# A change to a kernel

A Trainium2 kernel in raw Bass. Each change is traced through the code before it is run; then its result is given, and at the end why.

## The inputs

From the reference program:

~~~python
kernel_name = 'mk_xattn_ffn_d1_seqx_r8_6e47cb'
~~~

The reference program's inputs, by name, type and shape:

~~~text
x: float32 [4, 256, 128]
ctx_1024: float32 [4, 512, 128]
L0_xattn_cos: float32 [512, 32]
L0_xattn_sin: float32 [512, 32]
L0_xattn_ln_lat_g: float32 [128]
L0_xattn_ln_lat_b: float32 [128]
L0_xattn_ln_ctx_g: float32 [128]
L0_xattn_ln_ctx_b: float32 [128]
L0_xattn_Wq: float32 [128, 1024]
L0_xattn_Wkv: float32 [128, 2048]
L0_xattn_Wo: float32 [1024, 128]
L0_xattn_bo: float32 [128]
L0_ffn_gamma1: float32 [128]
L0_ffn_Wq: float32 [128, 128]
L0_ffn_bq: float32 [128]
L0_ffn_Wdown: float32 [128, 64]
L0_ffn_bdown: float32 [64]
L0_ffn_Wup: float32 [64, 256]
L0_ffn_bup: float32 [256]
L0_ffn_Wo: float32 [128, 128]
L0_ffn_bo: float32 [128]
L0_ffn_gamma2: float32 [128]
L0_ffn_Wg: float32 [128, 8]
L0_ffn_bg: float32 [8]
L0_ffn_We: float32 [8, 128, 128]
~~~

## The kernel

This version passes the check below. Parts that the changes do not touch are left out, as marked.

~~~python
import concourse.bass as bass
from concourse import mybir
from contextlib import ExitStack
fp32 = mybir.dt.float32
fp32r = mybir.dt.float32r
ALU = mybir.AluOpType
ACT = mybir.ActivationFunctionType
AX = mybir.AxisListType.X
NB = 4
NT = 256
NS = 512
D = 128
H = 16
DH = 64
HALF = DH // 2
INNER = H * DH
PAIRS = H // 2
NPAIR = NB * PAIRS
TT = NT // 128
SC = NS // 128
# ... lines 21 to 30 left out
KV_AHEAD = 2
KEYS_AHEAD = 3
# ... lines 33 to 41 left out
AFTER = NPAIR + 1
# ... lines 43 to 81 left out
    "mean_square": [(11, 1)],
    "sum_experts_0": [(16, 0)],
    "sum_experts_1a": [(16, 1)],
    "sum_experts_1b": [(17, 0)],
# ... lines 86 to 93 stand in the diff
        return (slot, place) == (NPAIR - 2, 1)
    last = NPAIR if step.startswith("weigh_1") else NPAIR - 1
    if b >= LAST - 1 and slot > last:
        return False
    return b < LAST and places[-1 if b == LAST - 1 else 0] == (slot - PAIRS * (b + 1), place)
def side_step(slot, pos):
    for b in range(NB):
# ... lines 101 to 104 left out
        if name and (b < LAST - 1 or slot < NPAIR):
# ... lines 106 to 110 left out
FIRST_BANKS = {("cos_T", 0): 3, ("sin_T", 0): 2, ("lat_T", 0): 3}
# ... lines 112 to 114 left out
    for slot in range(-KEYS_AHEAD, AFTER + 1):
# ... lines 116 to 128 left out
def value_units(slot):
# ... lines 130 to 132 left out
    if p >= PAIRS - 2 and b + 1 < NB:
        first = 8 * (b + 1) + 2 * (p - (PAIRS - 2))
        return [first, first + 1]
    if 1 <= p <= 4 and 0 <= b < NB:
# ... lines 137 to 140 left out
def queries_ahead(slot):
    return 1 <= slot <= NPAIR - KEYS_AHEAD - 1 and not (side_step(slot - 1, "b") or side_step(slot - 1, "c")
                                                       or value_units(slot - 1))
def after_outputs(slot):
    step = side_step(slot, "a")
    return step is not None and step[0] == "norm0"
def projections():
    units = []
# ... lines 149 to 155 stand in the diff
                units.append(("values", n))
    return units
PROJECTIONS = projections()
PLACE = {unit: i for i, unit in enumerate(PROJECTIONS)}
def xattn_ffn(nc, x, ctx, cos, sin, ln_lat_g, ln_lat_b, ln_ctx_g, ln_ctx_b, Wq, Wkv, Wo, bo,
              gamma1, f_Wq, f_bq, f_Wdown, f_bdown, f_Wup, f_bup, f_Wo, f_bo, gamma2, f_Wg, f_bg, f_We, out):
    es = ExitStack()
    with es:
# ... lines 164 to 167 left out
        def sem(name):
            return es.enter_context(nc.semaphore(name))
        x_in = sb("x_in", [128, NB * TT, D])
        ctx_in = sb("ctx_in", [128, 2, SC, D])
        cos_in = sb("cos_in", [128, SC, HALF])
        sin_in = sb("sin_in", [128, SC, HALF])
        prod = sb("prod", [128, TT, G * G * GD])
        wk_in, wv_in = (prod[:, 0, i * INNER:(i + 1) * INNER] for i in range(2))
        wq_in = prod[:, 1, 0:INNER]
        cosT = sb("cosT", [128, NS])
        sinT = sb("sinT", [128, NS])
# ... lines 179 to 186 left out
        ident = sb("ident", [128, 128])
        sign = sb("sign", [128, 1])
        sum_rows = sb("sum_rows", [128, 56])
        spread = sb("spread", [128, PAIRS, 128], fp32r)
        wkA = sb("wkA", [128, 2, INNER], fp32r)
        wqS = sb("wqS", [128, 2, INNER], fp32r)
        wvS = sb("wvS", [128, 2, INNER], fp32r)
# ... lines 194 to 208 left out
        l_stat = sb("l_stat", [128, TT, 6])
        l_mv = sb("l_mv", [128, TT, 2])
        l_rstd = sb("l_rstd", [128, TT])
        lat_2 = sb("lat_2", [128, TT, D])
        ctxT_f = sb("ctxT_f", [128, NS])
        latT_f = sb("latT_f", [128, NT])
        ctxT = sb("ctxT", [128, 2, 2, NS], fp32r)
        latT = sb("latT", [128, 2, NT], fp32r)
        kcos = sb("kcos", [128, 2, NS])
        ksin = sb("ksin", [128, 2, NS])
        kswap = sb("kswap", [128, 2, NS])
        krot = sb("krot", [128, 2, NS])
# ... lines 221 to 225 left out
        spread_f = u[:, :, 0:128]
# ... lines 227 to 230 left out
        odd = sb("odd", [128, 1])
# ... lines 232 to 259 left out
        pj_k = [pb(f"pj_k{i}") for i in range(2)]
        pv_bank = pb("pv")
        sum_bank = pb("sums")
# ... lines 263 to 267 left out
        side_banks = [pb("side")] + sc_bank + [own_bank] + pj_k + [pv_bank, sum_bank]
        ld = {n: sem(f"ld_{n}") for n in ("wk", "trig", "x", "wv", "wq", "bias", "wo", "ffn")}
        ld_ctx = [sem(f"ld_ctx{b}") for b in range(NB)]
        ld_vec = [sem(f"ld_vec{i}") for i in range(6)]
        s_const = sem("s_const")
# ... lines 273 to 275 left out
        s_wqhi = sem("s_wqhi")
        s_wvhi = sem("s_wvhi")
        s_wk = sem("s_wk")
        s_wq = sem("s_wq")
        s_wv = sem("s_wv")
        s_spread = sem("s_spread")
        s_kv_columns = sem("s_kv_columns")
        s_cstat = sem("s_cstat")
        s_crstd = sem("s_crstd")
        s_ctxn = sem("s_ctxn")
        s_lstat = sem("s_lstat")
# ... lines 287 to 292 stand in the diff
        s_kproj = sem("s_kproj")
        s_kmul = sem("s_kmul")
        s_kswap = [sem(f"s_kswap{i}") for i in range(2)]
        s_krot = sem("s_krot")
        s_khi = sem("s_khi")
        s_klo = sem("s_klo")
        s_qproj = sem("s_qproj")
# ... lines 300 to 307 left out
        s_pv = sem("s_pv")
        s_sum = sem("s_sum")
        s_u = sem("s_u")
# ... lines 311 to 358 left out
        def f(ap):
            return ap.bitcast(fp32)
# ... lines 361 to 364 left out
        def taken(name, b):
            k, n = SIDE[name, b]
            return s_side_free[k], n + 1
        def outputs_bank(j):
            return sc_bank[0] if j == NPAIR - 1 else pv_bank
        def value_bank(n):
            return first_value_banks[n] if value_units_at_first(n) else pj_k[PLACE["values", n] % 2]
# ... lines 372 to 378 stand in the diff
            return att_bank if in_bank(b, t) else att[:, :, :]
        def second_queries(b, t):
            if (b, t) == (LAST, 1):
                return side_banks[SIDE["query/1", LAST][0]][:, 0:D]
            return q2_bank if in_bank(b, t) else q2[:, :]
        @block.sync
        def _(sp):
# ... lines 386 to 388 left out
            def load_ctx(b):
                if b >= 2:
                    sp.wait_ge(s_ctxn, b - 1)
                sp.dma_start(ctx_in[:, b % 2, :, :], ctx_v[:, SC * b:SC * b + SC, :]).then_inc(ld_ctx[b], 16)
# ... lines 393 to 397 left out
            sp.dma_start(wk_in, Wkv[:, 0:INNER]).then_inc(ld["wk"], 16)
            load_vec((0, 1))
            sp.dma_start(x_in[:, 0:TT, :], x_v[:, 0:TT, :]).then_inc(ld["x"], 16)
            sp.dma_start(wq_in, Wq).then_inc(ld["wq"], 16)
            sp.dma_start(wv_in, Wkv[:, INNER:2 * INNER]).then_inc(ld["wv"], 16)
            load_vec((2, 3, 4, 5))
            load_ctx(1)
            sp.dma_start(x_in[:, TT:NB * TT, :], x_v[:, TT:NB * TT, :]).then_inc(ld_tokens, 16)
            def swap_halves(j):
                sp.wait_ge(s_kmul, 2 * j + 1)
                if j >= 2:
                    sp.wait_ge(s_krot, j - 1)
                for r in range(4):
                    to, at = HALF * r, HALF * (r ^ 1)
                    if j or r < 2:
                        sp.dma_start(kswap[to:to + HALF, j % 2, :], ksin[at:at + HALF, j % 2, :])\
                            .then_inc(s_kswap[j % 2], 16)
            later = []
            for dst, src, name in (
                     (wo[:, :, :], Wo.rearrange("(g p) n -> p g n", p=128), "wo"), (fwq[:, :], f_Wq, "ffn"),
                     (fwdown[:, :], f_Wdown, "ffn"), (fwup[:, :], f_Wup, "ffn"), (fwo[:, :], f_Wo, "ffn"),
                     (fwg[:, :], f_Wg, "ffn"), (fwe[:, :, :], f_We.rearrange("e d f -> d e f"), "ffn"),
                     (bdown_c[:, :], f_bdown.rearrange("(p a) -> p a", a=1), "bias")):
                later.append((dst, src, name))
# ... lines 422 to 431 stand in the diff
                    sp.wait_ge(t_y[0], 1)
                    sp.dma_start(out_v[LAST, :, 0, :], x_in[:, TT * LAST, :]).then_inc(s_out, 16)
                sp.wait_ge(s_y, TT * (b + 1))
                sp.dma_start(out_v[b], x_in[:, TT * b:TT * b + TT, :]).then_inc(s_out, 16)
            sp.wait_ge(s_out, 16 * (LAST + TT))
        @block.tensor
        def _(pe):
# ... lines 439 to 442 left out
            def bank_free(kind, n):
                if PLACE[kind, n] < 2:
                    return
                kind, n = PROJECTIONS[PLACE[kind, n] - 2]
                if kind == "keys":
                    pe.wait_ge(s_kmul, 2 * n + 2)
                elif kind == "queries":
                    pe.wait_ge(s_qlo, n + 1)
                else:
                    pe.wait_ge(s_v, n + 1)
# ... lines 453 to 479 stand in the diff
                    pe.wait_ge(s_v, n - 1)
                rows = slice(128 * c, 128 * c + 128)
                cols = slice(512 * half, 512 * half + 512)
                split3(value_bank(n)[:, :], ctxT[:, b % 2, 0, rows], ctxT[:, b % 2, 1, rows], wvS[:, 0, cols], wvS[:, 1, cols])\
                    .then_inc(s_vproj, 1)
            def scores(j, half):
                if half == 0:
                    pe.wait_ge(s_klo, j + 1)
                    pe.wait_ge(s_qlo, j + 1)
                if j or half:
                    pe.wait_ge(s_exp, 2 * j + half)
                for c in range(2):
                    chunk = slice(128 * (2 * half + c), 128 * (2 * half + c) + 128)
                    for k_part, q_part in ((0, 0), (0, 1), (1, 0)):
                        for h in range(2):
                            rows = slice(DH * h, DH * h + DH)
                            last = nc.tensor.matmul(sc[:, h, c * NT:(c + 1) * NT], ks[rows, j % 3, k_part, chunk],
# ... lines 497 to 499 left out
            def times_values(j):
# ... lines 501 to 503 left out
                if j == NPAIR - 1:
                    pe.wait_ge(s_exp, 2 * NPAIR)
# ... lines 506 to 513 left out
            def sums(j):
# ... lines 515 to 518 left out
                if j == 1:
                    pe.wait_ge(s_const, 2)
# ... lines 521 to 538 left out
            def bank_ready(name, b, k, n):
# ... lines 540 to 543 left out
                elif k == 1:
                    pe.wait_ge(s_u, NPAIR)
                elif k == 2:
                    pe.wait_ge(s_exp, 2 * NPAIR)
                elif k == 6:
                    pe.wait_ge(s_u, NPAIR - 1)
                elif k == 7:
                    pe.wait_ge(s_recS, NB)
                elif k >= 4:
                    pe.wait_ge(s_qlo, NPAIR)
                    pe.wait_ge(s_kmul, 2 * NPAIR)
                    pe.wait_ge(s_v, 8 * NB)
# ... lines 556 to 559 left out
            def side_product(name, b):
# ... lines 561 to 567 left out
                if source and not adds:
                    pe.wait_ge(*taken(f"{source}/{tile}" if tile else source, b))
                def columns(t):
                    return slice(0, D) if tile else slice(t * D, (t + 1) * D)
                def residual_first(width, addend):
                    nc.tensor.matmul(side[:, 0:width], ident[:, :], addend, start=True, stop=False)
                    pe.wait_ge(*taken(f"{source}/{tile}" if tile else source, b))
# ... lines 575 to 578 left out
                elif name in ("cos_T", "sin_T"):
                    pe.wait_ge(s_const, 1)
                    pe.wait_ge(ld["trig"], 32)
# ... lines 582 to 589 left out
                elif name.startswith("norm"):
                    if name == "norm0":
                        pe.wait_ge(s_recS, b + 1)
                    if name == "norm0" and b == 0:
                        pe.wait_ge(s_spread, 1)
                    for i in range(2):
                        p = 2 * int(name[4]) + i
                        dst = side[:, i * NT:(i + 1) * NT]
                        last = nc.tensor.matmul(dst, spread[:, p, :], recS[:, 1, :], start=True, stop=True)
                elif name == "out_proj":
                    if b == 0:
                        pe.wait_ge(ld["wo"], 16)
                    if tile == "0":
                        pe.wait_ge(s_xb, b + 1)
                    for t in tiles:
                        if tile:
                            nc.tensor.matmul(side[:, 0:D], ident[:, :], x_in[:, TT * b + t, :], start=True, stop=False)
                        for p in range(PAIRS):
                            if t == 0 and p % 2 == 0:
                                pe.wait_ge(*taken(f"norm{p // 2}", b))
                            last = nc.tensor.matmul(side[:, columns(t)], on[:, p, 128 * t:128 * t + 128],
                                                    wo[:, p, :], start=(p == 0 and not tile), stop=(p == PAIRS - 1))
                elif name == "h_T":
                    if tile:
                        pe.wait_ge(*taken(f"out_proj/{tile}", b))
# ... lines 615 to 631 left out
                elif name == "keyval2":
# ... lines 633 to 636 left out
                    for t in tiles:
                        at = 0 if tile else 2 * D * t
                        cols = slice(2 * D, 4 * D) if tile == "0" else slice(0, 2 * D)
# ... lines 640 to 680 left out
                elif name.startswith("moe"):
                    t, half = divmod(int(name[3]), 2)
# ... lines 683 to 755 left out
        def _(act):
            def own(ins):
                own.n += 1
                ins.then_inc(own_act, 1)
                act.wait_ge(own_act, own.n)
            own.n = 0
            act.dma_start(cos_in[:, :, :], cos.rearrange("(p c) i -> p c i", c=SC)).then_inc(ld["trig"], 16)
            act.dma_start(sin_in[:, :, :], sin.rearrange("(p c) i -> p c i", c=SC)).then_inc(ld["trig"], 16)
            act.preload_act_table(ACT.Exp)
            def key_hi(j):
                act.wait_ge(s_krot, j + 1)
                if j >= 3:
                    act.wait_ge(s_score, 2 * (j - 3) + 2)
                nc.scalar.activation(ks[:, j % 3, 0, :], krot[:, j % 2, :], ACT.Copy).then_inc(s_khi, 1)
            def query_hi(j):
                act.wait_ge(s_qproj, j + 1)
                if j >= 2:
                    act.wait_ge(s_score, 2 * (j - 2) + 2)
                nc.scalar.activation(qs[:, j % 2, 0, :], query_bank(j)[:, 0:NT], ACT.Copy).then_inc(s_qhi, 1)
            def value_copy(n):
                b, unit = divmod(n, 8)
                half, c = divmod(unit, SC)
                act.wait_ge(s_vproj, n + 1)
                if b:
                    act.wait_ge(s_pv, PAIRS * (b - 1) + (PAIRS // 2 if half == 0 else PAIRS))
                nc.scalar.activation(v[:, c, 512 * half:512 * half + 512], value_bank(n)[:, :], ACT.Copy).then_inc(s_v, 1)
            def exps(j, half):
                act.wait_ge(s_score, 2 * j + half + 1)
                if j >= 3 and half == 0:
                    act.wait_ge(s_pv, j - 2)
                    act.wait_ge(s_sum, (j - 1) // 2)
                nc.scalar.activation(e[:, j % 3, :, 2 * half:2 * half + 2, :].rearrange("p h c n -> p h (c n)"),
                                     sc[:, :, :], ACT.Exp, scale=SCALE).then_inc(s_exp, 1)
            def attention_copy(j):
                act.wait_ge(s_pv, j + 1)
                if j >= PAIRS:
                    act.wait_ge(*taken(f"norm{j % PAIRS // 2}", j // PAIRS - 1))
                nc.scalar.activation(u[:, j % PAIRS, :], outputs_bank(j)[:, 0:NT], ACT.Copy).then_inc(s_u, 1)
# ... lines 794 to 797 left out
            def take(name, b):
# ... lines 799 to 804 left out
                if name == "ctx_T":
# ... lines 806 to 809 left out
                    else:
                        act.wait_ge(s_ctxT, b)
                    nc.scalar.activation(ctxT_f[:, :], side[:, :], ACT.Identity, scale=CTX_G, bias=CTX_B)\
                        .then_inc(free, 1)
                elif name in ("cos_T", "sin_T"):
                    act.wait_ge(*made(name, b))
                    dst = (cosT if name == "cos_T" else sinT)[:, :].rearrange("q (p c) -> q c p", c=SC)
                    if name == "cos_T":
                        nc.scalar.activation(dst, side.rearrange("q (c p) -> q c p", c=SC), ACT.Copy).then_inc(free, 1)
# ... lines 819 to 822 left out
                elif name == "lat_T":
# ... lines 824 to 827 left out
                    else:
                        act.wait_ge(s_latT, b)
                    nc.scalar.activation(latT_f[:, :], side[:, 0:NT], ACT.Identity, scale=LAT_G, bias=LAT_B)\
                        .then_inc(free, 1)
                elif name == "h_T":
# ... lines 833 to 835 left out
                    nc.scalar.activation(hT[:, to], side[:, at], ACT.Copy, scale=GAM1).then_inc(free, 1)
# ... lines 837 to 839 left out
                elif name == "query_down":
                    if b == 0:
                        act.wait_ge(ld["bias"], 16 * 6)
# ... lines 843 to 845 left out
                elif name == "o_T":
                    act.wait_ge(*made(whole, b))
                    nc.scalar.activation(oT[:, to], side[:, at], ACT.Copy).then_inc(free, 1)
                elif name == "h2_T":
# ... lines 850 to 852 left out
                    nc.scalar.activation(h2T[:, to], side[:, at], ACT.Copy, scale=GAM2).then_inc(free, 1)
                elif name.startswith("moe"):
                    t, half = divmod(int(name[3]), 2)
# ... lines 856 to 859 left out
                    if half == 0 and b:
                        act.wait_ge(s_y, TT * (b - 1) + t + 1)
                    act.wait_ge(*made(name, b))
                    for i in range(4):
                        last = nc.scalar.activation(moe[:, t, 4 * half + i, :], side[:, D * i:D * i + D], ACT.Copy,
                                                    scale=gate[:, t, 4 * half + i:4 * half + i + 1])
                        last.then_inc(free if i == 3 else s_moe, 1)
# ... lines 867 to 883 stand in the diff
                elif t == 0:
                    act.wait_ge(*taken("logits", LAST))
                else:
                    act.wait_ge(s_attm, TT * LAST + 1)
                a = weights(b, t).rearrange("p h g -> p (h g)")
                nc.scalar.activation(a, a, ACT.Exp, scale=SCALE2).then_inc(s_atte, 1)
            def scale_gates(b):
                act.wait_ge(s_gden, b + 1)
                if b:
                    act.wait_ge(*taken("moe3", b - 1))
                for i in range(TT):
                    nc.scalar.activation(gate[:, i, :], gl[:, i, :], ACT.Copy, scale=gden[:, i:i + 1]).then_inc(s_gate, 1)
            def order_columns():
                act.wait_ge(ld["ffn"], 16 * 6)
                act.wait_ge(ld["bias"], 16 * 6)
                for src, dst in ((fwup, fwkv), (fbup_r, fbkv)):
                    of_heads = src[:, :].rearrange("p (g c) -> p g c", g=G)
                    for i in range(4):
# ... lines 902 to 904 left out
                        nc.scalar.activation(to, part, ACT.Copy).then_inc(s_kv_columns, 1)
                for src, dst in ((fwg, fwg_less), (fbg_r, fbg_less)):
                    nc.scalar.activation(dst[:, :], src[:, :], ACT.Copy, scale=-1.0).then_inc(s_kv_columns, 1)
# ... lines 908 to 920 left out
            def first_residual(t):
                bank = side_banks[SIDE[f"out_proj/{t}", LAST][0]]
                act.wait_ge(t_stat, t + 1)
                nc.scalar.activation(x_in[:, TT * LAST + t, :], bank[:, 0:D], ACT.Copy).then_inc(t_row, 1)
            def from_bank(name, dst):
                k = SIDE[name, LAST][0]
                act.wait_ge(*made(name, LAST))
                nc.scalar.activation(dst, side_banks[k][:, 0:dst.shape[1]], ACT.Copy).then_inc(s_side_free[k], 1)
# ... lines 929 to 935 left out
            def root_norm(t):
                b = LAST - 1
                act.wait_ge(s_rr2, LAST)
                act.wait_ge(*taken("out_proj2", b))
# ... lines 940 to 945 left out
            def root_norm_tile(t):
                k = SIDE[f"out_proj2/{t}", LAST][0]
                act.wait_ge(t_rr2, t + 1)
                nc.scalar.activation(hn2[:, t, :], side_banks[k][:, 0:D], ACT.Copy, scale=rr2[:, t:t + 1])\
# ... lines 950 to 957 left out
            def weigh(t, experts):
# ... lines 959 to 962 left out
                for i in experts:
                    nc.scalar.activation(moe[:, t, i, :], side[:, D * (i - 4):D * (i - 4) + D], ACT.Copy,
                                         scale=gate_last[:, t, i:i + 1]).then_inc(t_weigh, 1)
            def gate_exps_last():
                b = LAST - 1
# ... lines 968 to 989 stand in the diff
                    for n in units[:1]:
                        value_copy(n)
                    units = units[1:]
                if slot < NPAIR - 3:
# ... lines 994 to 1000 stand in the diff
                if slot == PAIRS - 2:
                    order_columns()
            j = NPAIR - 2
            exps(j, 0)
            query_hi(j + 1)
            second_layer(j, "a")
            side_taken(j - 1, "b")
            exps(j, 1)
            side_taken(j, "a")
            exps(j + 1, 0)
            exps(j + 1, 1)
            side_taken(j + 1, "a")
            second_layer(j, "end")
            attention_copy(j - 1)
            take("moe3", LAST - 2)
            attention_copy(j)
            attention_copy(j + 1)
# ... lines 1018 to 1090 left out
        def _(dve):
            def own(ins):
                own.n += 1
                ins.then_inc(own_dve, 1)
                dve.wait_ge(own_dve, own.n)
            own.n = 0
            def split_lo(dst, whole, hi):
                return nc.vector.tensor_tensor(dst, whole, f(hi), ALU.subtract)
# ... lines 1099 to 1110 left out
            def ctx_statistics(b):
                dve.wait_ge(ld_ctx[b], 16)
                statistics(c_mv, c_stat, [ctx_in[:, b % 2, c, :] for c in range(SC)]).then_inc(s_cstat, 1)
            def ctx_normalise(b):
                dve.wait_ge(s_crstd, b + 1)
                if b:
                    dve.wait_ge(*made("ctx_T", b - 1))
                normalise(ctx_n, ctx_in[:, b % 2, :, :], c_mv, c_rstd, SC).then_inc(s_ctxn, 1)
            def tokens_statistics(b):
                if b < 2:
                    dve.wait_ge(ld_tokens if b else ld["x"], 16)
                statistics(l_mv, l_stat, [x_in[:, TT * b + t, :] for t in range(TT)]).then_inc(s_lstat, 1)
            def tokens_normalise(b):
                dve.wait_ge(s_lrstd, b + 1)
                if b:
                    dve.wait_ge(*made("lat_T", b - 1))
                normalise(lat_2, x_in[:, TT * b:TT * b + TT, :], l_mv, l_rstd, TT).then_inc(s_latn, 1)
            def split_ctxT(b):
                dve.wait_ge(*taken("ctx_T", b))
                if b >= 2:
# ... lines 1131 to 1151 stand in the diff
                split_lo(ks[:, j % 3, 1, :], krot[:, j % 2, :], ks[:, j % 3, 0, :]).then_inc(s_klo, 1)
            def add_chunks(j, half):
                dve.wait_ge(s_clip, 2 * j + half + 1)
                if j >= 2 and half == 0:
                    dve.wait_ge(s_sum, j // 2)
                nc.vector.tensor_tensor(e_added[:, j % 2, half, :, :], e[:, j % 3, :, 2 * half, :],
                                        e[:, j % 3, :, 2 * half + 1, :], ALU.add).then_inc(s_added, 1)
            def query_lo(j):
                dve.wait_ge(s_qhi, j + 1)
                split_lo(qs[:, j % 2, 1, :], query_bank(j)[:, 0:NT], qs[:, j % 2, 0, :]).then_inc(s_qlo, 1)
            def reciprocals(b):
                dve.wait_ge(s_sum, PAIRS // 2 * (b + 1))
                nc.vector.reciprocal(rec, sum_bank[:, 0:NT]).then_inc(s_rec, 1)
                dve.wait_ge(s_rec, b + 1)
                own(nc.vector.tensor_copy(recS[:, 0, :], rec))
                nc.vector.scalar_tensor_tensor(recS[:, 1, :], f(recS[:, 0, :]), odd[:, :], rec,
                                               ALU.mult, ALU.subtract).then_inc(s_recS, 1)
            def tokens(b):
                return x_in[:, TT * b:TT * b + TT, :]
# ... lines 1171 to 1184 left out
            def take(name, b):
# ... lines 1186 to 1200 left out
                elif name == "query_down":
                    if b == 0:
                        dve.wait_ge(ld["bias"], 16 * 6)
# ... lines 1204 to 1207 left out
                    nc.vector.tensor_tensor(q2[:, :], side[:, D:2 * D], fbq_r[:, :], ALU.add).then_inc(free, 1)
                elif name == "keyval2":
# ... lines 1210 to 1212 left out
                    nc.vector.tensor_tensor(kv2[:, :, :], side[:, :].rearrange("p (t n) -> p t n", t=TT),
                                            fbkv[:, 0:2 * D].unsqueeze(1).to_broadcast([128, TT, 2 * D]), ALU.add).then_inc(free, 1)
                    dve.wait_ge(*taken(name, b))
                elif name == "out_proj2":
# ... lines 1217 to 1220 left out
                    dve.wait_ge(*taken(name, b))
                    square_sums(ss2, xl[:, b % 2, :, :]).then_inc(s_ss2, 1)
                elif name == "gate":
                    dve.wait_ge(*made(name, b))
                    nc.vector.tensor_tensor(gl[:, :, :], side[:, 0:TT * NE].rearrange("p (t n) -> p t n", t=TT),
                                            twice(fbg_r), ALU.add).then_inc(free, 1)
                    dve.wait_ge(*taken(name, b))
                    own(nc.vector.tensor_reduce(gmax[:, :], gl[:, :, :], AX, ALU.max))
                    nc.vector.tensor_tensor(gl[:, :, :], gl[:, :, :],
                                            gmax[:, :].unsqueeze(2).to_broadcast([128, TT, NE]),
                                            ALU.subtract).then_inc(s_glm, 1)
# ... lines 1232 to 1238 left out
            def less_maximum(b, t):
                own(nc.vector.tensor_reduce(amax[:, t, :], weights(b, t), AX, ALU.max))
                nc.vector.tensor_tensor(weights(b, t), weights(b, t),
                                        amax[:, t, :].unsqueeze(2).to_broadcast([128, G, G]),
                                        ALU.subtract).then_inc(s_attm, 1)
            def first_less_maximum():
# ... lines 1245 to 1248 left out
                nc.vector.tensor_tensor(weights(LAST, 0), logits, amax[:, 0, :].unsqueeze(2).to_broadcast([128, G, G]),
                                        ALU.subtract).then_inc(s_side_free[k], 1)
# ... lines 1251 to 1256 left out
            def residual_statistics(t):
# ... lines 1258 to 1260 left out
                nc.vector.bn_aggr(f_mv[:, t, :], f_stat[:, t, :]).then_inc(t_stat, 1)
            def norm_tile(t):
# ... lines 1263 to 1265 left out
                nc.vector.tensor_scalar(hn[:, t, :], side_banks[k][:, 0:D], f_mv[:, t, 0:1], rr1[:, t:t + 1],
                                        ALU.subtract, ALU.mult).then_inc(s_side_free[k], 1)
            def gate_logits(t):
                k = SIDE[f"gate/{t}", LAST][0]
                dve.wait_ge(*made(f"gate/{t}", LAST))
                nc.vector.tensor_reduce(gmax[:, t:t + 1], side_banks[k][:, 0:NE], AX, ALU.min).then_inc(t_glm, 1)
            def gates_tile(t):
                dve.wait_ge(*taken(f"gate/{t}", LAST))
                own(nc.vector.reciprocal(gden[:, t:t + 1], gden[:, t:t + 1]))
                nc.vector.tensor_scalar(gate_last[:, t, :], gl[:, t, :], gden[:, t:t + 1], None, ALU.mult).then_inc(t_gate, 1)
            def gate_logits_of(b):
                dve.wait_ge(*made("gate", b))
                logits = side_banks[SIDE["gate", b][0]][:, 0:TT * NE].rearrange("p (t n) -> p t n", t=TT)
                nc.vector.tensor_reduce(gmax[:, :], logits, AX, ALU.min).then_inc(s_glm, 1)
            def gate_divisors(b):
                dve.wait_ge(*taken("gate", b))
# ... lines 1282 to 1320 left out
            def last_batches():
# ... lines 1322 to 1338 left out
                dve.wait_ge(*taken("keyval2/1", LAST))
# ... lines 1340 to 1343 left out
                dve.wait_ge(*taken("query/1", LAST))
# ... lines 1345 to 1370 left out
                nc.vector.tensor_tensor(row, row, moe[:, 1, 4, :], ALU.add).then_inc(t_y[1], 1)
# ... lines 1372 to 1389 left out
            def layer_norm_statistics(b):
                dve.wait_ge(*taken("out_proj", b))
# ... lines 1392 to 1404 left out
            def second_layer(slot, when):
                for b in range(NB):
# ... lines 1407 to 1412 left out
                    if stands("products_0", b, slot, when):
                        dve.wait_ge(*taken("keyval2", b))
# ... lines 1415 to 1445 left out
                last = nc.vector.memset(sign[HALF * r:HALF * r + HALF, :], 1.0 if r % 2 == 0 else -1.0)
            last.then_inc(s_sign, 1)
            ctx_statistics(0)
# ... lines 1449 to 1492 stand in the diff
                second_layer(slot, "late")
                side_taken(slot, "b")
                if more:
                    if slot == 1:
                        ctx_statistics(1)
                        tokens_statistics(1)
                    if p == 2:
                        ctx_normalise(b + 1)
                        tokens_normalise(b + 1)
# ... lines 1502 to 1508 stand in the diff
        @block.gpsimd
        def _(pool):
            def own(ins):
                own.n += 1
                ins.then_inc(own_pool, 1)
                pool.wait_ge(own_pool, own.n)
            own.n = 0
            def inverse_root(dst, var, eps):
                own(nc.gpsimd.tensor_scalar_add(dst, var, eps))
                return nc.gpsimd.tensor_tensor(dst, dst, half_p[:, 0:dst.shape[1]], ALU.pow)
# ... lines 1519 to 1521 left out
            def two_norms(dst, var, eps):
                own(nc.gpsimd.tensor_scalar(dst, var, 1.0 + eps, LN_EPS * eps, ALU.mult, ALU.add))
                return nc.gpsimd.tensor_tensor(dst, dst, half_p[:, 0:dst.shape[1]], ALU.pow)
            def tokens_rstd(b):
                pool.wait_ge(s_lstat, b + 1)
                two_norms(l_rstd[:, :], l_mv[:, :, 1], LN_EPS).then_inc(s_lrstd, 1)
            def mean_square_root(dst, ss):
                own(nc.gpsimd.tensor_scalar(dst[:, :], ss[:, :], 1.0 / D, RMS_EPS, ALU.mult, ALU.add))
                return nc.gpsimd.tensor_tensor(dst[:, :], dst[:, :], half_p[:, 0:TT], ALU.pow)
            nc.gpsimd.memset(half_p[:, :], -0.5)
            own(nc.gpsimd.memset(ident[:, :], 0.0))
            nc.gpsimd.affine_select(out=ident[:, :], in_=ident[:, :], compare_op=ALU.not_equal, fill=1.0, base=0,
                                    pattern=[[-1, 128]], channel_multiplier=1).then_inc(s_const, 1)
            own(nc.gpsimd.memset(sum_rows[:, :], 0.0))
            nc.gpsimd.memset(sum_rows[:, 24:32], 1.0).then_inc(s_const, 1)
            own(nc.gpsimd.memset(spread_f[:, :, :], 0.0))
            sp_v = spread_f[:, :, :].rearrange("k (i q) (h c) -> k i q h c", q=2, h=2)
            own(nc.gpsimd.affine_select(out=sp_v, in_=sp_v, compare_op=ALU.not_equal, fill=-1.0, base=0,
                                        pattern=[[-8, PAIRS // 2], [-64, 2], [-32, 2], [0, DH]], channel_multiplier=1))
            nc.gpsimd.affine_select(out=sp_v, in_=sp_v, compare_op=ALU.not_equal, fill=-1.0, base=-1,
                                    pattern=[[-8, PAIRS // 2], [-64, 2], [-32, 2], [0, DH]], channel_multiplier=1)\
# ... lines 1543 to 1555 stand in the diff
                pool.wait_ge(s_exp, 2 * j + half + 1)
                a = e[:, j % 3, :, 2 * half:2 * half + 2, :].rearrange("p h c n -> p h (c n)")
                nc.gpsimd.tensor_scalar(a, a, EXP_HIGH, EXP_LOW, ALU.min, ALU.max).then_inc(s_clip, 1)
            def second_norm(b):
                pool.wait_ge(s_ss2, b + 1)
                mean_square_root(rr2, ss2).then_inc(s_rr2, 1)
                tokens = x_in[:, TT * b:TT * b + TT, :]
                nc.gpsimd.tensor_tensor(tokens, tokens, xl[:, b % 2, :, :], ALU.add).then_inc(s_x23, 1)
            def last_residual(t):
                row = xl[:, LAST % 2, t, :]
                own(nc.gpsimd.tensor_scalar(row, x_in[:, TT * LAST + t, :], f_mv[:, t, 0:1], f_rstd[:, t:t + 1],
                                            ALU.subtract, ALU.mult))
                nc.gpsimd.tensor_tensor(row, row, fbo_r[:, :], ALU.add).then_inc(t_xlb, 1)
            def last_batches():
# ... lines 1570 to 1577 left out
                pool.wait_ge(*taken("query/0", LAST))
                pool.wait_ge(*taken("keyval2/0", LAST))
                pool.wait_ge(*taken("out_proj/1", LAST))
# ... lines 1581 to 1592 left out
                pool.wait_ge(*taken("out_proj2", before))
                nc.gpsimd.tensor_tensor(row, row, xl[:, before % 2, 0, :], ALU.add).then_inc(s_x23, 1)
# ... lines 1595 to 1600 left out
                pool.wait_ge(*taken("moe3", before))
                row = x_in[:, TT * before + 1, :]
                nc.gpsimd.tensor_tensor(row, row, xl[:, before % 2, 1, :], ALU.add).then_inc(s_y, 1)
                pool.wait_ge(t_weigh, 2)
                nc.gpsimd.tensor_tensor(moe[:, 0, 6, :], moe[:, 0, 6, :], moe[:, 0, 7, :], ALU.add).then_inc(t_rest, 1)
# ... lines 1606 to 1608 left out
                nc.gpsimd.tensor_tensor(row, row, moe[:, 0, 6, :], ALU.add).then_inc(t_y[0], 1)
                pool.wait_ge(t_weigh, 6)
                own(nc.gpsimd.tensor_tensor(moe[:, 1, 4:6, :], moe[:, 1, 4:6, :], moe[:, 1, 6:8, :], ALU.add))
                nc.gpsimd.tensor_tensor(moe[:, 1, 4, :], moe[:, 1, 4, :], moe[:, 1, 5, :], ALU.add).then_inc(t_rest, 1)
# ... lines 1613 to 1617 left out
            def add_experts(b, t, counts):
                pool.wait_ge(*taken(f"moe{2 * t + 1}", b))
# ... lines 1620 to 1628 left out
            def second_layer(slot, part):
                for b in range(NB):
                    if stands("add_bias", b, slot, part):
                        if b == 0:
                            pool.wait_ge(ld["bias"], 16 * 6)
                        pool.wait_ge(s_latn, b + 1)
                        tokens = x_in[:, TT * b:TT * b + TT, :]
                        nc.gpsimd.tensor_tensor(tokens, tokens, bo_r[:, :].unsqueeze(1).to_broadcast([128, TT, D]),
                                                ALU.add).then_inc(s_xb, 1)
# ... lines 1638 to 1646 left out
                    if stands("products_1a", b, slot, part):
                        pool.wait_ge(*taken("keyval2", b))
# ... lines 1649 to 1660 left out
                    if stands("sum_experts_0", b, slot, part):
                        pool.wait_ge(s_x23, b + 1)
                        sum_experts(b, 0)
                    if stands("sum_experts_1a", b, slot, part) and b < LAST - 2:
# ... lines 1665 to 1682 stand in the diff
            last_batches()
_INS = ['x', 'ctx_1024', 'L0_xattn_cos', 'L0_xattn_sin', 'L0_xattn_ln_lat_g', 'L0_xattn_ln_lat_b',
        'L0_xattn_ln_ctx_g', 'L0_xattn_ln_ctx_b', 'L0_xattn_Wq', 'L0_xattn_Wkv', 'L0_xattn_Wo', 'L0_xattn_bo',
        'L0_ffn_gamma1', 'L0_ffn_Wq', 'L0_ffn_bq', 'L0_ffn_Wdown', 'L0_ffn_bdown', 'L0_ffn_Wup', 'L0_ffn_bup',
# ... lines 1687 to 1706 left out
~~~

## The check

Each version is built for the chip and then run in the instruction-level simulator with its race detector on. The run must end, and the outputs must be finite and agree with the reference within bounds. A version can fail by a data race, a semaphore race, a deadlock, NaN or inf, wrong values, a read of memory that it has not written, or a refusal by the build. The simulator fills memory that was never written with NaN and refuses most reads of bytes that still belong to an earlier tile.

## Change 1, to the kernel above

~~~diff
--- before.py
+++ after.py
@@ -86,8 +86,10 @@
 }
 MIXED = [6, 4]
 PREP_STEPS = {(3, "b"): "ctx_T", (6, "a"): "lat_T"}
-WARM_UP = {"ctx_T": 13, "cos_T": 0, "sin_T": 0, "lat_T": 10, "queries": 6, "scores": 6}
-FIRST_STEPS = [("ctx_T", 0), ("cos_T", 0), ("sin_T", 0), ("lat_T", 0)]
+WARM_UP = {"ctx_T": 13, "sin_T": 0, "cos_T": 0, "lat_T": 6, "queries": 8, "scores": 14}
+FIRST_STEPS = [("ctx_T", 0), ("sin_T", 0), ("cos_T", 0), ("lat_T", 0)]
+FIRST_QUERIES = 2 * 128
+FIRST_VALUES = 512
 def stands(step, b, slot, place):
     places = OWN_STEPS[step]
     if step == "add_bias" and b == LAST:
@@ -149,7 +151,7 @@
     for slot in range(-KEYS_AHEAD, AFTER):
         if slot + KEYS_AHEAD < NPAIR:
             units.append(("keys", slot + KEYS_AHEAD))
-        if 0 <= slot + 1 < NPAIR:
+        if 1 <= slot + 1 < NPAIR:
             units.append(("queries", slot + 1))
         for n in value_units(slot):
             if not value_units_at_first(n):
@@ -287,6 +289,7 @@
         s_lrstd = sem("s_lrstd")
         s_latn = sem("s_latn")
         s_ctxT = sem("s_ctxT")
+        s_first_hi = sem("s_first_hi")
         s_latT = sem("s_latT")
         s_side = [sem(f"s_side{k}") for k in range(SIDE_BANKS)]
         s_side_free = [sem(f"s_side_free{k}") for k in range(SIDE_BANKS)]
@@ -372,7 +375,7 @@
         def key_bank(j):
             return pj_k[PLACE["keys", j] % 2]
         def query_bank(j):
-            return pj_k[PLACE["queries", j] % 2]
+            return pj_k[PLACE["queries", j] % 2] if j else sum_bank
         def in_bank(b, t):
             return t == (1 if b == LAST else 0)
         def weights(b, t):
@@ -422,10 +425,10 @@
             for dst, row in ((bo_r, bo), (fbo_r, f_bo), (fbq_r, f_bq), (fbup_r, f_bup), (fbg_r, f_bg)):
                 later.append((dst[:, :], row.rearrange("(a n) -> a n", a=1).to_broadcast([128, row.shape[0]]), "bias"))
             for j in range(NPAIR):
-                if j in (2, PAIRS):
+                if j in (PAIRS // 2, PAIRS):
                     load_ctx(2 + j // PAIRS)
                 swap_halves(j)
-                for dst, src, name in later[3 * j - 3:3 * j] if j else ():
+                for dst, src, name in later[4 * j - 12:4 * j - 8] if j >= 3 else ():
                     sp.dma_start(dst, src).then_inc(ld[name], 16)
             for b in range(LAST):
                 if b == LAST - 1:
@@ -453,27 +456,43 @@
             def keys(j):
                 b, p = divmod(j, PAIRS)
                 cols = slice(128 * p, 128 * p + 128)
+                if j == 0:
+                    pe.wait_ge(s_wk, 1)
+                    pe.wait_ge(s_first_hi, 1)
+                    dst = key_bank(j)[:, :]
+                    nc.tensor.matmul(dst, wkA[:, 0, cols], ctxT[:, 0, 0, :], start=True, stop=False)
+                    nc.tensor.matmul(dst, wkA[:, 1, cols], ctxT[:, 0, 0, :], start=False, stop=False)
+                    pe.wait_ge(s_ctxT, 1)
+                    nc.tensor.matmul(dst, wkA[:, 0, cols], ctxT[:, 0, 1, :], start=False, stop=True).then_inc(s_kproj, 1)
+                    return
                 if p == 0:
                     pe.wait_ge(s_ctxT, b + 1)
-                if j == 0:
-                    pe.wait_ge(s_wk, 1)
                 bank_free("keys", j)
                 split3(key_bank(j)[:, :], wkA[:, 0, cols], wkA[:, 1, cols], ctxT[:, b % 2, 0, :],
                        ctxT[:, b % 2, 1, :]).then_inc(s_kproj, 1)
             def queries(j):
                 b, p = divmod(j, PAIRS)
+                cols = slice(128 * p, 128 * p + 128)
+                if j == 0:
+                    pe.wait_ge(s_wq, 1)
+                    pe.wait_ge(s_first_hi, 2)
+                    dst = query_bank(j)[:, 0:NT]
+                    nc.tensor.matmul(dst, wqS[:, 0, cols], latT[:, 0, :], start=True, stop=False)
+                    nc.tensor.matmul(dst, wqS[:, 1, cols], latT[:, 0, :], start=False, stop=False)
+                    pe.wait_ge(s_latT, 1)
+                    nc.tensor.matmul(dst, wqS[:, 0, cols], latT[:, 1, :], start=False, stop=True).then_inc(s_qproj, 1)
+                    return
                 if p == 0:
                     pe.wait_ge(s_latT, b + 1)
-                if j == 0:
-                    pe.wait_ge(s_wq, 1)
+                if j == 2:
+                    pe.wait_ge(s_wq, 2)
                 bank_free("queries", j)
-                cols = slice(128 * p, 128 * p + 128)
                 split3(query_bank(j)[:, 0:NT], wqS[:, 0, cols], wqS[:, 1, cols], latT[:, 0, :], latT[:, 1, :]).then_inc(s_qproj, 1)
             def values(n):
                 b, unit = divmod(n, 8)
                 half, c = divmod(unit, SC)
-                if n == 0:
-                    pe.wait_ge(s_wv, 1)
+                if n in (0, SC):
+                    pe.wait_ge(s_wv, 1 + n // SC)
                 if not value_units_at_first(n):
                     bank_free("values", n)
                 elif n >= 2:
@@ -867,17 +886,18 @@
             act.wait_ge(ld["wk"], 16)
             nc.scalar.activation(wkA[:, 0, :], wk_in, ACT.Copy).then_inc(s_wkhi, 1)
             take("ctx_T", 0)
+            take("sin_T", 0)
             take("cos_T", 0)
-            take("sin_T", 0)
-            act.wait_ge(ld["wv"], 16)
-            nc.scalar.activation(wvS[:, 0, :], wv_in, ACT.Copy).then_inc(s_wvhi, 1)
             act.wait_ge(s_kmul, 1)
             for r in (2, 3):
                 to, at = HALF * r, HALF * (r ^ 1)
                 act.dma_start(kswap[to:to + HALF, 0, :], ksin[at:at + HALF, 0, :]).then_inc(s_kswap[0], 16)
             act.wait_ge(ld["wq"], 16)
-            nc.scalar.activation(wqS[:, 0, :], wq_in, ACT.Copy).then_inc(s_wqhi, 1)
+            nc.scalar.activation(wqS[:, 0, 0:FIRST_QUERIES], wq_in[:, 0:FIRST_QUERIES], ACT.Copy).then_inc(s_wqhi, 1)
             take("lat_T", 0)
+            act.wait_ge(ld["wv"], 16)
+            nc.scalar.activation(wvS[:, 0, 0:FIRST_VALUES], wv_in[:, 0:FIRST_VALUES], ACT.Copy).then_inc(s_wvhi, 1)
+            nc.scalar.activation(wqS[:, 0, FIRST_QUERIES:], wq_in[:, FIRST_QUERIES:], ACT.Copy).then_inc(s_wqhi, 1)
             def weight_exps(b, t):
                 if b < LAST:
                     act.wait_ge(s_attm, TT * b + t + 1)
@@ -968,22 +988,28 @@
                 act.wait_ge(s_glm, b + 1)
                 gate_exps_from("gate", b, 0).then_inc(s_gle, 1)
                 gate_exps_from("gate", b, 1).then_inc(s_side_free[SIDE["gate", b][0]], 1)
-            for slot in range(-KEYS_AHEAD, NPAIR - 2):
+            query_hi(0)
+            key_hi(0)
+            nc.scalar.activation(wvS[:, 0, FIRST_VALUES:], wv_in[:, FIRST_VALUES:], ACT.Copy).then_inc(s_wvhi, 1)
+            exps(0, 0)
+            query_hi(1)
+            key_hi(1)
+            value_copy(0)
+            value_copy(1)
+            exps(0, 1)
+            value_copy(2)
+            value_copy(3)
+            for slot in range(1, NPAIR - 2):
                 side_taken(slot - 1, "c")
-                if 0 <= slot < NPAIR:
-                    exps(slot, 0)
+                exps(slot, 0)
                 side_taken(slot, "a")
-                if 0 <= slot + 1 < NPAIR:
-                    query_hi(slot + 1)
-                if 1 <= slot <= NPAIR:
-                    attention_copy(slot - 1)
+                query_hi(slot + 1)
+                if slot == 1:
+                    key_hi(2)
+                attention_copy(slot - 1)
                 if side_step(slot, "b") == ("moe0", 0):
                     scale_gates(0)
-                if slot == 0:
-                    value_copy(0)
-                    value_copy(1)
-                if 0 <= slot < NPAIR:
-                    exps(slot, 1)
+                exps(slot, 1)
                 units = value_units(slot)
                 step = side_step(slot, "b")
                 if step and step[0].startswith("moe"):
@@ -994,7 +1020,7 @@
                     side_taken(slot, "b")
                 for n in units:
                     value_copy(n)
-                if 0 <= slot + KV_AHEAD < NPAIR:
+                if slot + KV_AHEAD < NPAIR:
                     key_hi(slot + KV_AHEAD)
                 second_layer(slot, "end")
                 gate_exps(slot)
@@ -1131,21 +1157,30 @@
                     dve.wait_ge(s_kproj, PAIRS * (b - 1))
                     dve.wait_ge(s_vproj, 8 * (b - 1))
                 hi, lo = ctxT[:, b % 2, 0, :], ctxT[:, b % 2, 1, :]
-                own(nc.vector.tensor_copy(hi, ctxT_f[:, :]))
+                if b:
+                    own(nc.vector.tensor_copy(hi, ctxT_f[:, :]))
+                else:
+                    nc.vector.tensor_copy(hi, ctxT_f[:, :]).then_inc(s_first_hi, 1)
+                    dve.wait_ge(s_first_hi, 1)
                 split_lo(lo, ctxT_f[:, :], hi).then_inc(s_ctxT, 1)
             def split_latT(b):
                 dve.wait_ge(*taken("lat_T", b))
                 if b:
                     dve.wait_ge(s_qproj, PAIRS * b)
-                own(nc.vector.tensor_copy(latT[:, 0, :], latT_f[:, :]))
+                if b:
+                    own(nc.vector.tensor_copy(latT[:, 0, :], latT_f[:, :]))
+                else:
+                    nc.vector.tensor_copy(latT[:, 0, :], latT_f[:, :]).then_inc(s_first_hi, 1)
+                    dve.wait_ge(s_first_hi, 2)
                 split_lo(latT[:, 1, :], latT_f[:, :], latT[:, 0, :]).then_inc(s_latT, 1)
-            def key_products(j):
-                if j == 0:
-                    dve.wait_ge(*taken("sin_T", 0))
+            def key_products(j, parts=(0, 1)):
                 if j >= 2:
                     dve.wait_ge(s_krot, j - 1)
                 dve.wait_ge(s_kproj, j + 1)
-                for dst, trig in ((ksin, sinT), (kcos, cosT)):
+                for i in parts:
+                    if j == 0:
+                        dve.wait_ge(*taken("cos_T" if i else "sin_T", 0))
+                    dst, trig = ((ksin, sinT), (kcos, cosT))[i]
                     nc.vector.tensor_tensor(dst[:, j % 2, :], key_bank(j)[:, :], trig[:, :], ALU.mult).then_inc(s_kmul, 1)
             def key_lo(j):
                 dve.wait_ge(s_khi, j + 1)
@@ -1449,44 +1484,60 @@
             ctx_normalise(0)
             dve.wait_ge(s_wkhi, 1)
             split_lo(wkA[:, 1, :], wk_in, wkA[:, 0, :]).then_inc(s_wk, 1)
+            dve.wait_ge(ld["x"], 16)
+            for t in range(TT):
+                last = nc.vector.bn_stats(l_stat[:, t, :], x_in[:, t, :])
+            own(last)
             split_ctxT(0)
-            tokens_statistics(0)
-            key_products(0)
-            key_products(1)
+            for t in range(TT):
+                last = nc.vector.bn_aggr(l_mv[:, t, :], l_stat[:, t, :])
+            last.then_inc(s_lstat, 1)
+            key_products(0, (0,))
             tokens_normalise(0)
+            key_products(0, (1,))
+            key_products(1, (0,))
             dve.wait_ge(s_wqhi, 1)
-            split_lo(wqS[:, 1, :], wq_in, wqS[:, 0, :]).then_inc(s_wq, 1)
+            split_lo(wqS[:, 1, 0:FIRST_QUERIES], wq_in[:, 0:FIRST_QUERIES], wqS[:, 0, 0:FIRST_QUERIES]).then_inc(s_wq, 1)
             split_latT(0)
+            dve.wait_ge(s_kmul, 2)
+            dve.wait_ge(s_kswap[0], 64)
+            nc.vector.tensor_tensor(krot[:, 0, :], kcos[:, 0, :], kswap[:, 0, :], ALU.add).then_inc(s_krot, 1)
+            key_products(1, (1,))
+            query_lo(0)
             key_lo(0)
-            query_lo(0)
-            for slot in range(-KEYS_AHEAD, AFTER):
+            key_products(2)
+            dve.wait_ge(s_wqhi, 2)
+            split_lo(wqS[:, 1, FIRST_QUERIES:], wq_in[:, FIRST_QUERIES:], wqS[:, 0, FIRST_QUERIES:]).then_inc(s_wq, 1)
+            query_lo(1)
+            key_lo(1)
+            key_products(3)
+            dve.wait_ge(s_const, 3)
+            nc.vector.tensor_copy(spread[:, :, :], spread_f[:, :, :]).then_inc(s_spread, 1)
+            own(nc.vector.tensor_reduce(odd[:, :], ident.rearrange("p (a two) -> p two a", two=2)[:, 1, :], AX, ALU.add))
+            add_chunks(0, 0)
+            for slot in range(1, AFTER):
                 b, p = divmod(slot, PAIRS)
-                more = 0 <= b < NB - 1
-                if 1 <= slot <= PAIRS:
+                more = b < NB - 1
+                if slot <= PAIRS:
                     add_chunks(slot - 1, 1)
                 side_taken(slot - 1, "c")
-                if 2 <= slot + KEYS_AHEAD < NPAIR:
+                if slot + KEYS_AHEAD < NPAIR:
                     key_products(slot + KEYS_AHEAD)
                 if more and p == 4:
                     split_ctxT(b + 1)
                 second_layer(slot, "first")
-                if slot == 0:
-                    dve.wait_ge(s_const, 3)
-                    nc.vector.tensor_copy(spread[:, :, :], spread_f[:, :, :]).then_inc(s_spread, 1)
-                    own(nc.vector.tensor_reduce(odd[:, :], ident.rearrange("p (a two) -> p two a", two=2)[:, 1, :],
-                                                AX, ALU.add))
                 if not after_outputs(slot):
                     side_taken(slot, "a")
                 second_layer(slot, "early")
-                if 1 <= slot + 1 < NPAIR:
+                if slot + 1 < NPAIR:
                     query_lo(slot + 1)
                 if more and p == 6:
                     split_latT(b + 1)
                 if after_outputs(slot):
                     side_taken(slot, "a")
-                if 1 <= slot + 1 < NPAIR:
+                if slot + 1 < NPAIR:
                     key_lo(slot + 1)
-                if 0 <= b < NB - 2 and p == 4:
+                if b < NB - 2 and p == 4:
                     ctx_statistics(b + 2)
                     tokens_statistics(b + 2)
                 second_layer(slot, "mid")
@@ -1502,7 +1553,7 @@
                 if p == 2 and 1 <= b <= NB:
                     take("out_proj", b - 1)
                 second_layer(slot, "end")
-                if 0 <= slot < PAIRS:
+                if slot < PAIRS:
                     add_chunks(slot, 0)
             side_taken(AFTER - 1, "c")
             last_batches()
@@ -1543,13 +1594,17 @@
                 .then_inc(s_const, 1)
             ctx_rstd(0)
             tokens_rstd(0)
-            pool.wait_ge(s_wvhi, 1)
-            nc.gpsimd.tensor_tensor(wvS[:, 1, :], wv_in, f(wvS[:, 0, :]), ALU.subtract).then_inc(s_wv, 1)
+            def values_lo(half):
+                cols = slice(0, FIRST_VALUES) if half == 0 else slice(FIRST_VALUES, INNER)
+                pool.wait_ge(s_wvhi, half + 1)
+                nc.gpsimd.tensor_tensor(wvS[:, 1, cols], wv_in[:, cols], f(wvS[:, 0, cols]), ALU.subtract).then_inc(s_wv, 1)
             def rotate(j):
                 pool.wait_ge(s_kmul, 2 * j + 2)
                 pool.wait_ge(s_kswap[j % 2], 64 * (j // 2 + 1))
                 if j >= 2:
                     pool.wait_ge(s_klo, j - 1)
+                else:
+                    pool.wait_ge(s_krot, 1)
                 nc.gpsimd.tensor_tensor(krot[:, j % 2, :], kcos[:, j % 2, :], kswap[:, j % 2, :], ALU.add)\
                     .then_inc(s_krot, 1)
             def clip(j, half):
@@ -1665,18 +1720,25 @@
                         add_experts(b, 1, (4,))
                     if stands("sum_experts_1b", b, slot, part) and b < LAST - 2:
                         add_experts(b, 1, (2, 1, 0))
-            for slot in range(-KEYS_AHEAD, AFTER):
+            pool.wait_ge(s_klo, 1)
+            values_lo(0)
+            rotate(1)
+            clip(0, 0)
+            clip(0, 1)
+            values_lo(1)
+            rotate(2)
+            for slot in range(1, AFTER):
                 b, p = divmod(slot, PAIRS)
-                if 0 <= slot + KV_AHEAD < NPAIR:
+                if slot + KV_AHEAD < NPAIR:
                     rotate(slot + KV_AHEAD)
                 second_layer(slot, -1)
-                if 0 <= slot < NPAIR:
+                if slot < NPAIR:
                     clip(slot, 0)
                 second_layer(slot, 0)
-                if 0 <= slot < NPAIR:
+                if slot < NPAIR:
                     clip(slot, 1)
                 second_layer(slot, 1)
-                if 0 <= b < NB - 1:
+                if b < NB - 1:
                     if p == 1:
                         ctx_rstd(b + 1)
                         tokens_rstd(b + 1)
~~~

### Trace

1. Hunks in order.
- `FIRST_STEPS` swaps sin_T before cos_T; `WARM_UP` counts change; new `FIRST_QUERIES` = 256, `FIRST_VALUES` = 512.
- `projections` drops ("queries", 0): every later `PLACE` falls by one.
- New semaphore `s_first_hi`; `query_bank(0)` becomes `sum_bank`.
- SP: `load_ctx(2)` at j=4; `later` issued four at a time from j=3.
- PE: keys(0), queries(0) unrolled with `s_first_hi`; waits `s_wq`>=2 at j=2, `s_wv`>=2 at n=4.
- ACT: `wqS` and `wvS` high parts split by columns; slots below 1 unrolled; `key_hi(2)` in slot 1.
- DVE: `s_first_hi` increments, `key_products` in parts, rotate(0) moved here, prologue unrolled.
- POOL: `values_lo` halves, `rotate(1)` waits `s_krot`>=1, prologue unrolled.

2. `PLACE`. Before: k0, k1, k2, q0, k3, q1, k4. After: k0=0, k1=1, k2=2, k3=3, q1=4, k4=5, q2=6. `bank_free` follows the list: k2 waits `s_kmul`>=2, k3 waits `s_kmul`>=4, q1 waits `s_kmul`>=6 (k2's products), k4 waits `s_kmul`>=8, q2 waits `s_qlo`>=2. Banks alternate consistently: k2 and q1 share `pj_k[0]`, k3 and k4 share `pj_k[1]`.

3. `s_kmul` counts on DVE: (0,sin)=1, (0,cos)=2, (1,sin)=3, (1,cos)=4, key_products(2)=5,6, (3)=7,8. `swap_halves(j)` at 2j+1 still names the sin product, `rotate` at 2j+2 the cos product. The meaning of each count is preserved.

4. Does key_products(1,(0,)) read `sinT` unguarded? It follows the j=0 waits on the same queue, `taken("sin_T", 0)` and `taken("cos_T", 0)`. Banks come from `FIRST_BANKS` by name (cos_T 3, sin_T 2, lat_T 3); ACT takes ctx_T, sin_T, cos_T, lat_T, matching `FIRST_STEPS`, so cos_T still precedes lat_T in bank 3.

5. `s_first_hi`. Both increments come from DVE, with `dve.wait_ge(s_first_hi, 1)` between them, so counts 1 and 2 are unambiguous. keys(0) reads `ctxT[:, 0, 0]` after count 1 and the low part after `s_ctxT`>=1; the three terms hi·hi, lo·hi, hi·lo run start=True, False, False/stop. queries(0) mirrors it with count 2 and `s_latT`>=1.

6. `sum_bank` as query bank. Readers: query_hi(0) after `s_qproj`>=1, query_lo(0) after `s_qhi`>=1. Can sums overwrite it early? scores(0,0) waits `s_qlo`>=1 on PE, and the sums depend on exponentials of those scores, so they stand later on PE. Whether a warm-up matmul targets `sum_bank` is in lines left out.

7. Split weights. `s_wqhi` 1 covers columns 0:256, i.e. pairs 0 and 1; DVE's low part gives `s_wq`=1. queries(2) needs columns 256:384 and waits `s_wq`>=2, given after `s_wqhi`>=2. For values, n=0..3 have half 0 (columns 0:512, `s_wv`>=1), n=4 has half 1 (`s_wv`>=2). The two `s_wv` increments are GpSimd instructions over all partitions, each core finishing the first before the second, with `clip` waits between.

8. Statistics. `bn_stats` for t=0,1, `own(last)`, then `bn_aggr`, the last carrying `s_lstat`. `own` orders the read of `l_stat`; `tokens_rstd(0)` waits `s_lstat`>=1 and covers the first `bn_aggr` by DVE's in-order queue. `ld["x"]` is awaited explicitly.

9. Rotate(0) on DVE waits `s_kmul`>=2 (own write of `kcos`) and `s_kswap[0]`>=64: SP's r=0,1 give 32, ACT's r=2,3 give 32. Could j=2's swaps fill the count? They wait `s_krot`>=1, which this instruction gives. `s_krot` now has two incrementing engines; rotate(1) waits `s_krot`>=1, so count 1 is DVE's and count 2 is POOL's. rotate(2) waits `s_klo`>=1 before overwriting `krot[:, 0]`.

10. Deadlock trace of the start. DVE key_products(0,sin) needs keys(0) and ACT's sin_T; ACT waits `s_kmul`>=1 only after taking cos_T. tokens_normalise(0) needs POOL's tokens_rstd(0), free. The `wqS` low part needs `s_wqhi`=1, issued before `take("lat_T", 0)`. key_products(1,sin) before split_latT(0) needs keys(1) on PE ahead of queries(0); the old order had both key_products before `tokens_normalise(0)`, so keys(1) stood ahead of lat_T. query_lo(0), key_lo(0) follow ACT's query_hi(0), key_hi(0), which need queries(0) and `s_krot`=1. keys(2) waits `s_kmul`>=2, reached before split_latT. keys(3) waits `s_kmul`>=4, given after rotate(0). The PE prologue itself is left out.

11. ACT runs exps(0,0) before query_hi(1) and key_hi(1). scores(0,0) needs only `s_klo`>=1, `s_qlo`>=1. If PE puts queries(1) first, it waits `s_kmul`>=6, given after key_lo(0): reachable. POOL: `s_klo`>=1, values_lo(0), rotate(1) (`s_kmul`>=4, swaps of j=1), clip(0,0). key_hi(1) then gets `s_krot`=2; value_copy(0), (1) need `s_wv`=1, already given. exps(0,1) needs scores(0,1), waiting `s_exp`>=1. If keys(4) precedes it on PE, `s_kmul`>=8 needs key_products(3) after key_lo(1), which needs key_hi(1), issued before exps(0,1): no cycle.

12. key_products(2) waits `s_krot`>=1 and overwrites `ksin[:, 0]`, read by the swaps that rotate(0) awaited. key_products(3) waits `s_krot`>=2. rotate(2) comes after clip(0,1) and values_lo(1) (`s_wvhi`=2, given before exps(0,0)); key_hi(2) in slot 1 follows exps(1,0), key_lo(2) follows it, scores(2) follows that. exps(1,0) needs nothing from rotate(2).

13. Removed loop bodies. ACT's slot 0 copied `value_units(0)` through `units`; the prologue now copies 0..3. The slot-0 branch of `value_units` is left out; slots 1..4 yielding 4..7 fits the printed `1 <= p <= 4` line and keeps `s_v` in order. `add_chunks(0, 0)` and the `spread` copy are kept; add_chunks(0,1) runs at slot 1. DVE's key_lo(1), query_lo(1), key_products(3) replace slot 0. `side_taken(0, "c")` survives in slot 1; steps at (0,"a") or (0,"b") are not printed, and `PREP_STEPS` lists only 3 and 6.

14. SP. `later` has 8+5=13 entries: j=3 gives 0:4, j=4 4:8, j=5 8:12, j=6 12:16, so all 13 issue; six "ffn", six "bias". `order_columns` at slot 6 waits on them; swap_halves(6) depends on key_products(6) at slot 3, earlier. `load_ctx(2)` at j=4 waits `s_ctxn`>=1, long given; ctx_statistics(2) at slot 4 waits `ld_ctx[2]`, issued after swap_halves(3) with no cycle.

15. `prod` aliases `wk_in`, `wv_in`, `wq_in`. Their last reads (values_lo(1), the second `wqS` split) move later but remain in the prologues of POOL and DVE, ahead of second-layer products that depend on batch 0's whole attention through PE waits on `s_wq`>=2 and `s_wv`>=2.

16. Weighing. No printed line yields a certain fault. The riskiest new access is query 0 in `sum_bank`, closed by `pe.wait_ge(s_qlo, j + 1)` in scores(0,0); next is the shared `s_krot`, closed by `pool.wait_ge(s_krot, 1)`. Remaining exposure is a deadlock against the unprinted PE prologue order. The forecast is a pass.

Verdict before the run: it passes the check (chance of passing: 70 in 100).

### Result

The version failed with a data race.

~~~text
RaceCondition: Single-core race (core 0)
WRITE(u) without proper synchronization with prior op READ(u) which is DVE instruction #43, but this WRITE is only synchronized with DVE instructions through #42.
Prior Instruction I-3551 : DVE TensorCopy wait:S[s_const]>=3 out=[dt.float32r@spread_set:[[1024, 128], [1, 1024]]] in=[dt.float32@u_set:[[2048, 128], [256, 8], [1, 128]]]  update:S[s_spread]++1
Current Instruction I-2749 : ACT Activation wait:S[s_pv]>=1 out=[dt.float32@u_set:[[2048, 128], [1, 256]]] in=[dt.float32@pv_set:[[512, 128], [1, 256]], 0, 1, 0] func=ActivationFunctionType.Copy  update:S[s_u]++1
  Fil
~~~

## Trying a fix

The message names DVE instruction #43, the copy from `spread_f` into `spread`, as reader, and ACT's `attention_copy(0)`, waiting `s_pv`>=1, as writer; its tail is cut. `spread_f` is `u[:, :, 0:128]`, so `u[:, 0, :]` overlaps it. Before, the copy stood ahead of `query_lo(1)` and `key_lo(1)`. ACT runs `exps(1, 0)` first, and scores(1, 0) waits `s_klo`>=2 and `s_qlo`>=2, which covered the read. The change placed the copy after `key_lo(1)` and `key_products(3)`. The latter's last product is #42, reached likely through keys(4)'s `s_kmul`>=8; nothing covers #43. The write needs an order after the copy. `s_spread` already marks its completion, so a wait in `attention_copy(0)` keeps the new DVE order; later copies follow on ACT. No other printed writer of `u` needs it.

~~~diff
--- before.py
+++ after.py
@@ -807,4 +807,6 @@
                                      sc[:, :, :], ACT.Exp, scale=SCALE).then_inc(s_exp, 1)
             def attention_copy(j):
+                if j == 0:
+                    act.wait_ge(s_spread, 1)
                 act.wait_ge(s_pv, j + 1)
                 if j >= PAIRS:
~~~

The wait orders ACT's first write of `u` after the DVE read, and ACT's queue carries that to later writes. `s_spread` has one increment, so its count is exact. ACT was already ordered after #42, and #43 additionally needs only `s_const`>=3 from POOL's setup, so no cycle is added. The remaining risk is a second fault in the reordered prologue that this race hid, mostly against the unprinted PE order; the printed waits show none. Chance of passing: 85 in 100.

The patched version passed the check.

The run confirms that the ordering was missing and that the wait supplies it. This is a cure, though the patched version was not run on a chip. The new DVE order stays; ACT gives up only the chance to run its first attention copy before the `spread` copy ends. The route by keys(4) to #42 was a guess at left-out lines, and no run tested it. Placing the copy ahead of `query_lo(1)`, as before, is another place to mend.

## Why change 1 failed

The rule, which the message applies: a write must be ordered after an earlier read of the same bytes by another engine, and of its own queue an increment orders only what stands up to it. Before the change, the increments of `query_lo(1)` and `key_lo(1)` stood behind the read, so scores(1,0) carried the order to ACT.

The Trainium skill ("Trainium Architecture — The Big Picture") says engines synchronise only through semaphores and unsynchronised access to one memory is a real hazard. On a chip a late DVE could copy attention outputs into `spread[:, 0, :]` and spoil the norm matmul; the window is likely narrow (not run).

The trace in hindsight. Step 13 reached the place and closed it with "`add_chunks(0, 0)` and the `spread` copy are kept". It checked that the copy still exists and not where it now stands. The diff shows the order reversed against `query_lo(1)` and `key_lo(1)`. The printed view `spread_f` and the write in `attention_copy`, whose wait on `taken` applies only for `j >= PAIRS`, raise the question of what orders j=0 after the read. No printed wait did: in the failing version the printed lines await `s_spread` only on PE, at norm0.

Step 15 made this alias check for `prod` and skipped `u`. Step 16's "No printed line yields a certain fault" is therefore false, and so is its claim that the remaining exposure is a deadlock. The patched version passed with the PE order untouched. The counts of steps 3, 9 and 14 hold on recount.

To carry over. When a reordering moves a read within an engine's queue, be it direct or through a view such as `spread_f`, find the next writer of the same bytes on another engine and check which later increment of that queue it waited on. If the read now stands behind that increment, that order is gone, and another wait, already present or added, has to supply it.
